# A change to a kernel

A Trainium2 kernel in raw Bass. Each change is traced through the code before it is run; then its result is given, and at the end why.

## The inputs

The reference program's inputs, by name, type and shape:

~~~text
x: float32 [8, 256, 256]
ctx_1024: float32 [8, 256, 256]
fside_Bx1xSxS2_0: float32 [8, 1, 256, 256]
L0_attn_in_proj_w: float32 [256, 1288]
L0_attn_conv_weight: float32 [768, 1, 4]
L0_attn_conv_bias: float32 [768]
L0_attn_dt_bias: float32 [8]
L0_attn_A_log: float32 [8]
L0_attn_D_param: float32 [8]
L0_attn_norm_weight: float32 [512]
L0_attn_out_proj_w: float32 [512, 256]
L0_xattn_Wq: float32 [1024, 256]
L0_xattn_Wk: float32 [1024, 256]
L0_xattn_Wv: float32 [1024, 256]
L0_xattn_Wo: float32 [256, 1024]
L0_ffn_g1: float32 [256]
L0_ffn_g2: float32 [256]
L0_ffn_wq: float32 [256, 256]
L0_ffn_wk: float32 [256, 64]
L0_ffn_wv: float32 [256, 64]
L0_ffn_wo: float32 [256, 256]
L0_ffn_gate: float32 [256, 4]
L0_ffn_w1: float32 [4, 256, 768]
L0_ffn_w2: float32 [4, 768, 256]
L0_ffn_w3: float32 [4, 256, 768]
~~~

## The kernel

This version passes the check below. Parts that the changes do not touch are left out, as marked.

~~~python
from contextlib import ExitStack
import numpy as np
import concourse.bass as bass
from concourse import mybir
F32 = mybir.dt.float32
I32 = mybir.dt.int32
FR = mybir.dt.float32r
ALU = mybir.AluOpType
ACT = mybir.ActivationFunctionType
AX_X = mybir.AxisListType.X
P = 128
B, S, D = 8, 256, 256
# ... lines 13 to 17 left out
QT = S // P
# ... lines 19 to 23 left out
XH, XD = 16, 64
XI = XH * XD
ET = XI // P
AH, AKV, AD = 16, 4, 16
# ... lines 28 to 41 left out
SW = SLOTS + SLOTS % 2
# ... lines 43 to 61 left out
def semaphores(nc, ctx, stage, names):
    return {n: ctx.enter_context(nc.semaphore(f"{stage}_{n}")) for n in names.split()}
# ... lines 64 to 133 left out
def part_low(dve, out, psum, high, scale=None):
    return dve.scalar_tensor_tensor(out=out, in0=psum, scalar=1.0 if scale is None else scale,
                                    in1=high.bitcast(F32), op0=ALU.mult, op1=ALU.subtract)
# ... lines 137 to 143 left out
def load_weights(nc, ctx, I, W, RAWS, K, XN, ps, stored):
# ... lines 145 to 150 left out
    with ExitStack() as own:
# ... lines 152 to 155 left out
        high, low = W["win"]
# ... lines 157 to 172 left out
        def _(act):
# ... lines 174 to 177 left out
            act.activation(high[:, :, CONV], raw[:, :, CONV], ACT.Copy).then_inc(s["win_high"], 1)
            act.wait_ge(s["win_gate_in"], 16)
            act.activation(high[:, :, GATE], raw[:, :, GATE], ACT.Copy).then_inc(s["win_high"], 1)
            act.wait_ge(s["const_in"], 16)
            act.activation(K["identr"][:], K["const"][:, C_ID:C_ID + P], ACT.Copy).then_inc(s["identity_rounded"], 1)
            act.wait_ge(s["small_in"], 144)
            act.activation(K["alog"][:], K["alog"][:], ACT.Exp).then_inc(s["alog_exp"], 1)
            for k in range(KD):
                act.wait_ge(s["x_turned"], k + 1)
                part_high(act, K["uh"][:, k, :], ps[k][:]).then_inc(s["x_high"], 1)
        @block.vector
        def _(dve):
# ... lines 190 to 192 left out
            for i, cols in enumerate((CONV, GATE)):
                dve.wait_ge(s["win_high"], i + 1)
                dve.tensor_tensor(low[:, :, cols], raw[:, :, cols], high[:, :, cols].bitcast(F32),
                                  ALU.subtract).then_inc(s["win_low"], 1)
            for k in range(KD):
                dve.wait_ge(s["x_high"], k + 1)
                part_low(dve, K["ul"][:, k, :], ps[k][:], K["uh"][:, k, :]).then_inc(s["x_low"], 1)
# ... lines 200 to 206 left out
def project_values(pe, bank, n, context, W):
    t, half = n // 2, n % 2
    for k in range(KD):
        ins = split_matmul(pe, bank[:], [x[:, k, t * P:(t + 1) * P] for x in context],
                           [w[:, k, half * 512:(half + 1) * 512] for w in W["wv"]], k == 0, k == KD - 1)
    return ins
def gate_logits(pe, bank, K, W, ready):
    (hh, hl), gate = K["h"], W["gate"]
    for t in range(GT):
        for k in range(KD):
            ins = split_matmul(pe, bank[:, t * NE:(t + 1) * NE], [x[:, k, t * P:(t + 1) * P] for x in (hh, hl)],
# ... lines 218 to 220 left out
def project_dt(pe, bank, K, W):
    for k in range(KD):
        ins = split_matmul(pe, bank[0:NH, :], [w[:, k, PROJ - NH:PROJ] for w in W["win"]],
                           (K["uh"][:, k, :], K["ul"][:, k, :]), k == 0, k == KD - 1)
    return ins
def project_conv(pe, bank, n, K, W):
    w0 = DI + ORDER[n] * P
    for k in range(KD):
        ins = split_matmul(pe, bank[:], [w[:, k, w0:w0 + P] for w in W["win"]],
                           (K["uh"][:, k, :], K["ul"][:, k, :]), k == 0, k == KD - 1)
    return ins
def project_gate(pe, bank, t, K, W):
    for k in range(KD):
        ins = split_matmul(pe, bank[:], (K["uh"][:, k, t * P:(t + 1) * P], K["ul"][:, k, t * P:(t + 1) * P]),
                           [w[:, k, 0:DI] for w in W["win"]], k == 0, k == KD - 1)
    return ins
def stage_mamba(nc, ctx, g, I, W, RAWS, K, XN, XG, CX, ps, s, w, last):
    with ExitStack() as own:
        def sb(name, shape, dt=F32):
            return own.enter_context(nc.sbuf_tensor(f"a_{name}{g}", shape, dt))
# ... lines 241 to 259 left out
        J, T, DB, YO, SM = ps[0:2], ps[2:4], ps[4:6], ps[6], ps[7]
# ... lines 261 to 263 left out
        upto, after = K["const"][:, C_UPTO:C_UPTO + P], K["const"][:, C_AFTER:C_AFTER + P]
        AHEAD = 2 if g else 0
# ... lines 266 to 310 left out
        def _(pe):
# ... lines 312 to 322 left out
            for n in range(AHEAD, CT):
# ... lines 324 to 326 left out
                if g:
                    if n == AHEAD:
                        gate_logits(pe, T[1], K, W, s["logits_ready"])
                elif n == 0:
                    turn_dt()
                elif n <= GT:
                    project_gate(pe, ZB[n - 1], n - 1, K, W).then_inc(s["z_projected"], 1)
            def front(t):
# ... lines 335 to 361 left out
                for i, bank in enumerate(DB):
                    if t:
                        pe.wait_ge(s["decays_exp"], 2 * t - 1 + i)
                    elif i == 0:
                        pe.wait_ge(s["z_gated"], GT)
                    ins = pe.matmul(bank[:], after, av[:, t % 2, i * HH:(i + 1) * HH, :], start=True, stop=True)
# ... lines 368 to 395 left out
            def project(t):
# ... lines 397 to 399 left out
                for k in range(XT):
                    ins = split_matmul(pe, OUT[t][:, 0:D], (yh[:, t, k, :], yl[:, t, k, :]),
# ... lines 402 to 419 left out
            for n in range(4):
                ins = project_values(pe, ps[n], n, [x[:].rearrange("p (k n) -> p k n", k=KD) for x in K["context"]], W)
# ... lines 422 to 424 left out
        def _(act):
            if g == 0:
                act.wait_ge(s["dt_projected"], 1)
            act.activation(dtf, SM[0:NH, :], ACT.Copy).then_inc(s["dt_copied"], 1)
            def masks(t):
# ... lines 430 to 432 left out
                for h in range(NH):
                    ins = act.activation(av[:, t % 2, h, :], upto, ACT.Copy, scale=a[:, t, h:h + 1])
                ins.then_inc(s["decays_masked"], 1)
            for n in range(CT + 1):
                if n < CT:
                    f = ORDER[n]
                    if n >= AHEAD:
                        act.wait_ge(s["conv_projected"], n + 1 - AHEAD)
# ... lines 441 to 444 left out
                if g and n == CT:
                    act.wait_ge(s["logits_ready"], 1)
                    act.activation(K["logits"][:, (g - 1) * GT:g * GT, :], T[1][:, 0:GT * NE].rearrange("p (t e) -> p t e", e=NE),
                                   ACT.Copy).then_inc(s["logits_copied"], 1)
# ... lines 449 to 454 left out
                if 2 <= n < GT + 2:
                    t = n - 2
                    if t >= AHEAD:
                        act.wait_ge(s["z_projected"], t + 1 - AHEAD)
                    act.activation(zg[:, t, :], ZB[t][:], ACT.Silu).then_inc(s["z_gated"], 1)
            def high(t):
                act.wait_ge(s["y_turned"], t + 1)
                part_high(act, yh[:, t].rearrange("p k n -> p (k n)"), T[t % 2][:]).then_inc(s["y_high"], 1)
# ... lines 463 to 467 left out
            def split_high(i):
                n, k = SPLIT[i]
                act.wait_ge(*((w["wout_scaled"], 1) if n == "wout" else (w[f"{n}_in"], 16)))
                act.activation(piece_of(W[n][0], n, k, SIZE[n]), piece_of(RAWS[n], n, k, SIZE[n]),
                               ACT.Copy).then_inc(w["mamba_high"], 1)
            for t in range(GT):
                if t >= 2:
                    act.wait_ge(s["y_product"], t - 1)
                for j, bank in enumerate(DB):
                    act.wait_ge(s["decay_sums_half"], 2 * t + j + 1)
                    act.activation(lm[:, t % 2, j * HH:(j + 1) * HH, :], bank[:], ACT.Exp).then_inc(s["decays_exp"], 1)
# ... lines 479 to 484 left out
                if t >= 2:
                    squares(t - 2)
                    high(t - 2)
            squares(GT - 2)
            high(GT - 2)
            act.wait_ge(s["next_ctx"], 16)
            act.wait_ge(s["y_product"], GT)
            act.activation(context_high[:], CX[0][:].rearrange("p k n -> p (k n)"), ACT.Copy).then_inc(s["context_high"], 1)
            squares(GT - 1)
            high(GT - 1)
        @block.vector
        def _(dve):
            ch = Chain(dve, s["chain"])
            def convolve(n):
# ... lines 499 to 502 left out
                for k in range(1, TAPS):
                    if k > 1:
                        ch.sync()
                    ins = dve.scalar_tensor_tensor(out=out[:, :, k:], in0=src[:, :, 0:S - k],
# ... lines 507 to 529 left out
            def heads(ap):
                return ap.rearrange("p (h d) -> p h d", h=NH)
            def wide(ap):
                return ap.unsqueeze(2).to_broadcast([P, NH, HD])
            def front(t):
# ... lines 535 to 544 left out
                dve.tensor_tensor(heads(xd[:, t % 2, :]), heads(T[t % 2][:]), wide(dt[:, t, :]), ALU.mult).then_inc(s["x_times_dt"], 1)
            def decays(t):
# ... lines 547 to 549 left out
                if t % QT:
# ... lines 551 to 554 left out
                    dve.tensor_tensor(heads(xdd[:]), heads(xd[:, (t - 1) % 2, :]), wide(dec[:, t - 1, :]),
                                      ALU.mult).then_inc(s["x_decayed"], 1)
            def mid(t):
# ... lines 558 to 562 left out
                if t % QT:
                    dve.wait_ge(s["state_product"], t // QT + 1)
                    dve.wait_ge(s["chunk_decays_exp"], t + 1)
                    dve.tensor_tensor(heads(yo), heads(YO[:]), wide(dec[:, t, :]), ALU.mult).then_inc(s["state_part"], 1)
# ... lines 567 to 571 left out
            def low(t):
                dve.wait_ge(s["y_high"], t + 1)
                part_low(dve, yl[:, t].rearrange("p k n -> p (k n)"), T[t % 2][:],
                         yh[:, t].rearrange("p k n -> p (k n)")).then_inc(s["y_low"], 1)
            for i in range(GT + 1):
                if i < GT:
                    if i == 0:
                        if g == 0:
                            dve.wait_ge(w["wout_in"], 16)
                            dve.tensor_tensor(RAWS["wout"][:], RAWS["wout"][:],
                                              K["nw"][:].unsqueeze(2).to_broadcast([P, XT, D]),
# ... lines 583 to 592 left out
                if i >= 2:
                    low(i - 2)
            dve.wait_ge(s["y_squares"], GT)
            inverse_root(dve, ch, rs[:], ss[:], DI * SSM_EPS, (nt[:, 0], nt[:, 1], nt[:, 2]))
            low(GT - 1)
            for t in range(GT):
                dve.wait_ge(s["out_projected"], t + 1)
                dve.scalar_tensor_tensor(out=XG[:, t, :], in0=OUT[t][:, 0:D], scalar=rs[:, t:t + 1],
# ... lines 601 to 609 left out
def stage_cross(nc, ctx, g, W, RAWS, K, XN, XG, CX, KL, ps, s, w, last):
    with ExitStack() as own:
        def sb(name, shape, dt=F32):
            return own.enter_context(nc.sbuf_tensor(f"b_{name}{g}", shape, dt))
# ... lines 614 to 619 left out
        c = [e[:].rearrange("p (k n) -> p k n", k=KD) for e in (eh, el)]
        qst, kst = sb("qst", [P, 2, 2, GN], FR), sb("kst", [P, 2, 2, GN], FR)
        ql, kh, kl = sb("ql", [P, GN], FR), sb("kh", [P, GN], FR), sb("kl", [P, GN], FR)
        klst = KL
        va = sb("va", [P, GT, XH, XD])
        AHEAD, PB = 3, 4
        pp = sb("pp", [P, PB, QT, S])
# ... lines 627 to 638 stand in the diff
        def heads(part, j):
            if j < ET // 2:
                return first_heads[:, part, j, :]
            if j < ET // 2 + KD:
# ... lines 643 to 649 stand in the diff
            if n % 4 == 1 and n // 4 + 2 < ET:
                return n // 4 + 2, 0
            if n % 4 == 3 and n // 4 + 3 < ET:
                return n // 4 + 3, 1
            return None
        def tokens(b, qt):
            return slice((b * QT + qt) * P, (b * QT + qt + 1) * P)
# ... lines 657 to 661 left out
        def _(sp):
            clear(sp, last)
            for j in range(ET):
# ... lines 665 to 667 left out
                for hp in range(2):
                    for rows in own_rows:
                        sp.dma_start(kst[rows, j % 2, hp, :].bitcast(F32),
                                     kh[own_rows[hp], :].bitcast(F32)).then_inc(MK[j % 2], 16)
                sp.wait_ge(s["k_low"], j + 1)
                for hp in range(2):
                    for rows in own_rows:
                        sp.dma_start(klst[j % 2][rows, hp, :].bitcast(F32),
                                     kl[own_rows[hp], :].bitcast(F32)).then_inc(ML[j % 2], 16)
                sp.wait_ge(s["q_low"], j + 1)
                for hp in range(2):
                    sp.dma_start(qst[own_rows[1 - hp], j % 2, hp, :].bitcast(F32),
                                 ql[own_rows[hp], :].bitcast(F32)).then_inc(MQ[j % 2], 16)
        @block.gpsimd
        def _(pool):
            def normalise(n):
                pool.wait_ge(s["sums_inverted"], n + 1)
                pool.tensor_tensor(pp[:, n % PB], pp[:, n % PB], rc[:, n % PB].unsqueeze(2).to_broadcast([P, QT, S]),
                                   ALU.mult).then_inc(s["probs_normalised"], 1)
            for n in range(NHD):
                normalise(n)
                if n % 4 == 3 and n // 4 < len(SPLIT):
                    i = n // 4
                    name, k = SPLIT[i]
                    pool.wait_ge(w["cross_high"], i + 1)
                    pool.tensor_tensor(piece_of(W[name][1], name, k, SIZE[name]), piece_of(RAWS[name], name, k, SIZE[name]),
                                       piece_of(W[name][0], name, k, SIZE[name]).bitcast(F32),
                                       ALU.subtract).then_inc(w["cross_low"], 1)
# ... lines 696 to 710 stand in the diff
                                       [a[:, k, :] for a in x], k == 0, k == KD - 1)
                ins.then_inc(s["qk_projected"], 1)
            def scores(n):
                u, hp = n // 2, n % 2
                j, b = u // 2, u % 2
                if b == 0 and hp == 0:
                    pe.wait_ge(MQ[j % 2], 32 * (j // 2 + 1))
                    pe.wait_ge(MK[j % 2], 64 * (j // 2 + 1))
                    pe.wait_ge(ML[j % 2], 64 * (j // 2 + 1))
                if n >= 3:
                    pe.wait_ge(s["scores_masked"], 2 * (n - 2))
                for qt in range(QT):
                    out = S3[n % 3][:, qt * S:(qt + 1) * S]
                    pe.matmul(out, qst[:, j % 2, hp, tokens(b, qt)], klst[j % 2][:, hp, b * S:(b + 1) * S],
                              start=True, stop=False)
                    ins = pe.matmul(out, qst[:, j % 2, hp, tokens(b, qt)], kst[:, j % 2, hp, b * S:(b + 1) * S],
                                    start=False, stop=True)
                ins.then_inc(s["scores_ready"], 1)
            def turn(n):
# ... lines 730 to 732 left out
                else:
                    pe.wait_ge((s["q_low"], s["k_low"])[n], 2)
                for kt in range(QT):
                    for qt in range(QT):
                        ins = pe.transpose(T2[n % 2][:, kt * S + qt * P:kt * S + (qt + 1) * P],
                                           pp[:, n % PB, qt, kt * P:(kt + 1) * P], ident)
                ins.then_inc(s["probs_turned"], 1)
            def values(u):
# ... lines 741 to 762 stand in the diff
                if k == ET - 1:
                    ins.then_inc(s["out_projected"], 1)
            for t in range(GT):
                for k in range(KD):
                    ins = pe.transpose(T2[k][:, t * P:(t + 1) * P], XN[:, t, k * P:(k + 1) * P], ident)
            ins.then_inc(s["x_turned"], 1)
            project(0, 1)
# ... lines 770 to 777 left out
            pe.wait_ge(s["v_placed_by_scalar"], NV - 2)
            pe.wait_ge(s["v_placed_by_vector"], 2)
            project(2, 1)
            for n in range(AHEAD):
                scores(n)
            for n in range(NHD + 1):
                if n + AHEAD < NHD:
                    scores(n + AHEAD)
                if n == NHD:
# ... lines 787 to 790 left out
                if n < NHD:
                    turn(n)
                if next_projection(n):
                    project(*next_projection(n))
                if 24 <= n < 31:
                    project_out(0, n - 24)
                if NHD - 2 <= n < NHD:
                    project_out(1, 2 * (n - NHD + 2))
                    project_out(1, 2 * (n - NHD + 2) + 1)
            project_out(1, 6)
            project_out(0, 7)
            project_out(1, 7)
# ... lines 803 to 809 stand in the diff
                               ACT.Copy).then_inc(s["v_placed_by_scalar"], 1)
            def place(j, which):
                act.wait_ge(s["qk_projected"], projected(j, which))
                if which == 0:
                    if j >= 2:
                        act.wait_ge(s["scores_ready"], 4 * (j - 1))
                    for hp, r in enumerate(own_rows):
                        ins = act.activation(qst[r, j % 2, hp, :], bank_of(j, which)[r, :], ACT.Copy)
                    ins.then_inc(s["q_high"], 1)
                else:
                    if j:
                        act.wait_ge(MK[(j - 1) % 2], 64 * ((j - 1) // 2 + 1))
                        act.wait_ge(s["k_low"], j)
                    act.activation(kh[:], bank_of(j, which)[:], ACT.Copy).then_inc(s["k_high"], 1)
            def high(u):
                j, b = u // 2, u % 2
# ... lines 826 to 832 stand in the diff
                    act.wait_ge(s["values_ready"], n // 2)
                act.activation(pt[:, 0, :], T2[0][:], ACT.Copy).then_inc(s["probs_placed_by_scalar"], 1)
            place_v(0)
            act.wait_ge(s["x_turned"], 1)
            for k in range(KD):
                part_high(act, uh[:, k, :], T2[k][:]).then_inc(s["x_high"], 1)
            place(0, 1)
# ... lines 840 to 843 left out
            place_v(4)
            place_v(6)
            place(1, 0)
            place(1, 1)
            for n in range(NHD + AHEAD + 2):
                if n < NHD:
                    for qt in range(QT):
# ... lines 851 to 856 stand in the diff
                    place_probs(n - AHEAD)
                if n >= AHEAD and next_projection(n - AHEAD):
                    place(*next_projection(n - AHEAD))
                if n % 4 == 3 and n // 4 < len(SPLIT):
                    i = n // 4
                    name, k = SPLIT[i]
# ... lines 863 to 875 stand in the diff
            def masked(n):
                b = n // 2 % 2
                dve.wait_ge(s["scores_ready"], n + 1)
                if n >= PB:
                    dve.wait_ge(s["probs_turned"], n - PB + 1)
                for qt in range(QT):
                    dve.tensor_tensor_reduce(out=pp[:, n % PB, qt, :], in0=S3[n % 3][:, qt * S:(qt + 1) * S],
                                             in1=mask[:, b * QT + qt, :], scale=-1.0, scalar=3e38, op0=ALU.add,
                                             op1=ALU.min, accum_out=nm[:, n % PB, qt:qt + 1]).then_inc(s["scores_masked"], 1)
            def invert(n):
                dve.wait_ge(s["probs_exp"], 2 * (n + 1))
                dve.reciprocal(rc[:, n % PB], sums[:, n % PB]).then_inc(s["sums_inverted"], 1)
            def place(n):
                dve.wait_ge(s["probs_turned"], n + 1)
                if n >= 2:
                    dve.wait_ge(s["values_ready"], n // 2)
                dve.tensor_copy(pt[:, 1, :], T2[1][:]).then_inc(s["probs_placed_by_vector"], 1)
# ... lines 893 to 899 stand in the diff
                    dve.wait_ge(s["q_high"], j + 1)
                    if j:
                        dve.wait_ge(MQ[(j - 1) % 2], 32 * ((j - 1) // 2 + 1))
                    for hp, r in enumerate(own_rows):
                        ins = part_low(dve, ql[r, :], bank_of(j, which)[r, :], qst[r, j % 2, hp, :])
                    ins.then_inc(s["q_low"], 1)
                else:
                    dve.wait_ge(s["k_high"], j + 1)
                    if j:
                        dve.wait_ge(ML[(j - 1) % 2], 64 * ((j - 1) // 2 + 1))
                    part_low(dve, kl[:], bank_of(j, which)[:], kh[:]).then_inc(s["k_low"], 1)
            for k in range(KD):
                dve.wait_ge(s["x_high"], k + 1)
                part_low(dve, ul[:, k, :], T2[k][:], uh[:, k, :]).then_inc(s["x_low"], 1)
            place_low(0, 1)
            place_low(0, 0)
            place_v(5)
            place_v(7)
            place_low(1, 0)
            place_low(1, 1)
            for n in range(NHD + AHEAD + 2):
                if n < NHD:
                    masked(n)
                if 1 <= n <= NHD:
# ... lines 924 to 935 stand in the diff
                dve.wait_ge(s["residual_added"], t + 1)
                moments(dve, ch, XG[:, t, :], st[:, t, :], mv[:, t, :])
            for t in range(GT):
                add(t)
            ch.sync()
def stage_attention(nc, ctx, g, I, W, K, XN, XG, RAW, rows_of, ps, s, weights_in, last):
    weights, at_rows, at_out = rows_of
    with ExitStack() as own:
        def sb(name, shape, dt=F32):
            return own.enter_context(nc.sbuf_tensor(f"c_{name}{g}", shape, dt))
# ... lines 946 to 948 left out
        xr = sb("xr", [P, GT, D])
# ... lines 950 to 956 left out
        ln = sb("ln", [P, GT, D])
        sq, ss, rs = sb("sq", [P, D]), sb("ss", [P, GT]), sb("rs", [P, GT])
# ... lines 959 to 978 left out
        BB, SB, TB, OB = ps[0], ps[1:4], ps[4:6], ps[6:8]
        RB = (*SB, OB[0])
        NHD = 2 * AH
        PER = 2 * REP
        NEXT = (NHD - 10, NHD - 6)
        block = own.enter_context(nc.Block())
        FIRST = 2
        KB, QB, VB = TB, (OB[0], BB), (OB[1], OB[1])
# ... lines 987 to 992 left out
        def rows(r):
            return K["const"][:, C_ROW + r:C_ROW + r + 1]
        def half(t, hf):
            return t[:, :, hf * 2 * P:(hf + 1) * 2 * P]
        def turned(bank):
            return bank[:].rearrange("p (k n) -> p k n", k=KD)
# ... lines 999 to 1016 left out
        def _(pool):
# ... lines 1018 to 1026 left out
            for hf in range(2):
                pool.wait_ge(s["first_q_placed"], hf + 1)
                for r in range(FIRST, REP):
                    pool.tensor_scalar(qv[:, 0, r, cols(hf)], first_q(hf), rows(r), None,
                                       ALU.mult).then_inc(s["q_masked"], 1)
            for m in range(1, AKV):
# ... lines 1033 to 1035 left out
                for r in range(REP):
                    pool.tensor_scalar(qv[:, m % 2, r, :], qb, rows(r), None,
                                       ALU.mult).then_inc(s["q_masked"], 1)
        @block.tensor
        def _(pe):
            keep_busy(pe, OB[1], K, 16)
            transposes_in(pe, xr, ident, TB, KD, s["y_normed"], s["y_turned"])
            keep_busy(pe, OB[1], K, 10)
            pe.wait_ge(s["y_low"], KD)
            for t in range(GT):
                for k in range(KD):
                    ins = split_matmul(pe, ps[t][:, 0:AQKV], (uh[:, k, t * P:(t + 1) * P], ul[:, k, t * P:(t + 1) * P]),
# ... lines 1048 to 1059 left out
            def repeat_first(hf):
# ... lines 1061 to 1063 left out
                for part in range(2):
                    ins = pe.matmul(VB[hf][:, part * QT * P:(part + 1) * QT * P],
# ... lines 1066 to 1081 left out
            def scores(n):
# ... lines 1083 to 1097 left out
                else:
                    pe.wait_ge(s["scores_masked"], 2 * (n - 2))
                for qt in range(QT):
                    at, w = (b * QT + qt) * P, (qt + 1) * P
                    for part in range(2):
                        ins = pe.matmul(SB[n % 3][:, qt * P:qt * P + w], qv[:, m % 2, r, at:at + P],
                                        kv[:, m % 2, part, b * S:b * S + w], start=part == 0, stop=part == 1)
# ... lines 1105 to 1112 left out
            def values(n):
                u, hp = n // 2, n % 2
                b = where(n)[1]
                pe.wait_ge((s["probs_placed_by_scalar"], s["probs_placed_by_vector"])[n % 2], n // 2 + 1)
                if hp == 0 and u >= 2:
                    pe.wait_ge(s["heads_normalised"], u - 1)
                for qt, i, kt in ((0, 0, 0), (1, 1, 0), (1, 2, 1)):
                    at = (hp * QT + qt) * AKV * AVW
                    ins = pe.matmul(OB[u % 2][:, at:at + AKV * AVW], pt[:, n % 4, i * P:(i + 1) * P],
                                    v[:, b * QT + kt].rearrange("p a b -> p (a b)"), start=kt == 0, stop=kt == qt)
                ins.then_inc(s["values_ready"], 1)
            def turn_half(hf, src, bank, done):
                for k in range(KD):
                    for t in range(QT):
                        ins = pe.transpose(bank[:, (k * QT + t) * P:(k * QT + t + 1) * P],
# ... lines 1128 to 1131 left out
            keep_busy(pe, OB[1], K, 8)
# ... lines 1133 to 1140 left out
            for n in range(NHD + 1):
                if n + 2 < NHD:
                    scores(n + 2)
                if n < NHD:
# ... lines 1145 to 1159 left out
                if n == NHD - 2:
                    pe.wait_ge(s["heads_normalised"], (NHD - REP) // 2)
                    turn_half(0, ot, BB, s["heads_turned"])
            def project(t):
                pe.wait_ge(s["heads_low"], t // QT + 1)
                for k in range(KD):
                    ins = split_matmul(pe, RB[t][:, 0:D], (oh[:, k, t * P:(t + 1) * P], ol[:, k, t * P:(t + 1) * P]),
                                       [w[:, k, :] for w in W["awo"]], k == 0, k == KD - 1)
                ins.then_inc(s["out_projected"], 1)
            pe.wait_ge(s["scores_masked"], 2 * NHD)
            project(0)
            project(1)
            pe.wait_ge(s["heads_normalised"], NHD // 2)
            turn_half(1, ot, TB[0], s["heads_turned"])
            if g < NG - 1:
                pe.wait_ge(s["next_low"], KD)
                project_dt(pe, OB[1], K, W)
# ... lines 1177 to 1182 left out
            if g < NG - 1:
                project_conv(pe, RB[0], 1, K, W)
                project_gate(pe, RB[1], 0, K, W)
            else:
                keep_busy(pe, OB[1], K, 12)
            pe.wait_ge(s["h_normed"], GT)
            turn_half(1, xr, TB[0], s["h_turned"])
            if g < NG - 1:
                project_gate(pe, OB[0], 1, K, W).then_inc(s["next_projected"], 1)
                pe.wait_ge(s["next_projected"], 1)
        @block.scalar
        def _(act):
# ... lines 1195 to 1197 left out
            def split(t):
# ... lines 1199 to 1201 left out
                act.activation(ks[:, t, :, 0, :], k, ACT.Copy).then_inc(s["qk_high"], 1)
                act.activation(qs[:, t, :, 0, :], q, ACT.Copy).then_inc(s["qk_high"], 1)
            def copy_k(hf):
                act.wait_ge(s["k_turned"], hf + 1)
                act.activation(kT[:, cols(hf)], KB[hf][:, 0:QT * P], ACT.Copy).then_inc(s["k_copied"], 1)
            def mask_first(hf, r):
                act.wait_ge(s["first_q_built"], hf + 1)
                act.activation(qv[:, 0, r, cols(hf)], QB[hf][:, 0:QT * P], ACT.Copy, scale=rows(r)).then_inc(s["first_masked"], 1)
            def place_first_q(hf):
                act.wait_ge(s["first_q_built"], hf + 1)
                act.activation(first_q(hf), QB[hf][:, 0:QT * P], ACT.Copy).then_inc(s["first_q_placed"], 1)
            def place_first_kv(hf):
                act.wait_ge(s["first_kv_built"], hf + 1)
                act.activation(kv[:, 0, :, cols(hf)], VB[hf][:].rearrange("p (c n) -> p c n", c=2),
                               ACT.Copy).then_inc(s["first_kv_placed"], 1)
            def built(i):
                m, what = i // 3 + 1, i % 3
                act.wait_ge(s["built_ready"], i + 1)
                if what == 0:
                    act.wait_ge(s["q_masked"], 2 * (REP - FIRST) + REP * (m - 1))
                    ins = act.activation(qb, BB[:], ACT.Copy)
                else:
                    if m >= 2:
                        act.wait_ge(s["scores_ready"], PER * (m - 1))
                    ins = act.activation(kv[:, m % 2, what - 1, :], BB[:], ACT.Copy)
# ... lines 1227 to 1241 left out
            for n in range(NHD + 1):
                if n < NHD:
                    act.wait_ge(s["scores_masked"], 2 * n + 1)
                    act.activation(pp[:, n % 4, 0:P], pp[:, n % 4, 0:P], ACT.Exp, bias=nm[:, n % 4, 0:1],
                                   scale=-1.0).then_inc(s["probs_exp"], 1)
                    act.wait_ge(s["scores_masked"], 2 * n + 2)
                    act.activation(pp[:, n % 4, P:NB * P], pp[:, n % 4, P:NB * P], ACT.Exp, bias=nm[:, n % 4, 1:2],
                                   scale=-1.0).then_inc(s["probs_exp"], 1)
                if n >= 1 and n % 2:
# ... lines 1251 to 1254 left out
                    act.activation(pt[:, place % 4, :], TB[place % 2][:, 0:NB * P], ACT.Copy).then_inc(s["probs_placed_by_scalar"], 1)
# ... lines 1256 to 1261 left out
                if n == NHD - 1:
                    act.wait_ge(s["heads_turned"], 1)
                    part_high(act, half(oh, 0), turned(BB)).then_inc(s["heads_high"], 1)
# ... lines 1265 to 1271 left out
            part_high(act, half(oh, 1), turned(TB[0])).then_inc(s["heads_high"], 1)
# ... lines 1273 to 1275 left out
            for hf in range(2):
                act.wait_ge(s["h_turned"], hf + 1)
                for k in range(KD):
                    part_high(act, half(oh, hf)[:, k, :], turned(TB[1 - hf])[:, k, :], K["g2"][:, k:k + 1]).then_inc(s["h_high"], 1)
        @block.vector
        def _(dve):
# ... lines 1282 to 1293 left out
            for k in range(KD):
                dve.wait_ge(s["y_high"], k + 1)
                part_low(dve, ul[:, k, :], TB[k][:], uh[:, k, :], K["g1"][:, k:k + 1]).then_inc(s["y_low"], 1)
# ... lines 1297 to 1300 left out
            for t in range(GT):
                dve.wait_ge(s["qkv_projected"], t + 1)
                src, a, b = halves(ps[t][:, 0:NR * AD]), halves(ra[:, t % 2]), halves(rb[:, t % 2])
# ... lines 1304 to 1312 left out
                dve.tensor_copy(v[:, t, :, 0:AD],
                                ps[t][:, NR * AD:AQKV].rearrange("p (h d) -> p h d", d=AD)).then_inc(s["v_copied"], 1)
            def masked(n):
# ... lines 1316 to 1318 left out
                for qt in range(QT):
                    w = slice(qt * P, qt * P + (qt + 1) * P)
                    dve.tensor_tensor_reduce(out=pp[:, n % 4, w], in0=SB[n % 3][:, w], in1=causal[:, (QT - 1 - qt) * P:QT * P],
                                             scale=-AD ** -0.5, scalar=3e38, op0=ALU.add, op1=ALU.min,
                                             accum_out=nm[:, n % 4, qt:qt + 1]).then_inc(s["scores_masked"], 1)
# ... lines 1324 to 1328 left out
            def normalise(u):
# ... lines 1330 to 1332 left out
                src = OB[u % 2][:, 0:2 * QT * AKV * AVW].rearrange("p (h q d) -> p h q d", h=2, q=QT)
# ... lines 1334 to 1338 left out
            def next_norm(step):
# ... lines 1340 to 1343 left out
                elif step == GT:
# ... lines 1345 to 1347 left out
                elif step == GT + 1:
                    root_first(dve, ch, rstn[:], tmp)
                elif step == GT + 2:
# ... lines 1351 to 1355 left out
            for n in range(NHD + 3):
                if n < NHD:
# ... lines 1358 to 1360 left out
                if n - 3 in NEXT:
                    k = NEXT.index(n - 3)
                    dve.wait_ge(s["next_high"], k + 1)
                    part_low(dve, ul[:, k, :], BB[:], uh[:, k, :]).then_inc(s["next_low"], 1)
                if 1 <= n <= NHD and (n - 1) % 2:
# ... lines 1366 to 1368 left out
                if n == NHD:
                    dve.wait_ge(s["heads_high"], 1)
                    part_low(dve, half(ol, 0), turned(BB), half(oh, 0)).then_inc(s["heads_low"], 1)
            def add(t):
                dve.wait_ge(s["out_projected"], t + 1)
                dve.wait_ge(s["layer_norm_ready"], t + 1)
                dve.tensor_tensor(ln[:, t, :], ln[:, t, :], RB[t][:, 0:D], ALU.add).then_inc(s["h_ready"], 1)
# ... lines 1376 to 1378 left out
            def norm(hf):
                dve.wait_ge(s["h_squares"], QT * (hf + 1))
                two = slice(hf * QT, (hf + 1) * QT)
                inverse_root(dve, ch, rs[:, two], ss[:, two], D * RMS_EPS, (nt[:, 0, two], nt[:, 1, two], nt[:, 2, two]))
                for t in range(hf * QT, (hf + 1) * QT):
                    dve.tensor_scalar(xr[:, t, :], ln[:, t, :], rs[:, t:t + 1], float(D) ** 0.5,
                                      ALU.mult, ALU.mult).then_inc(s["h_normed"], 1)
            def low(hf):
                dve.wait_ge(s["h_high"], (hf + 1) * KD)
                for k in range(KD):
                    part_low(dve, half(ol, hf)[:, k, :], turned(TB[1 - hf])[:, k, :], half(oh, hf)[:, k, :],
                             K["g2"][:, k:k + 1]).then_inc(s["h_low"], 1)
            add(0)
            add(1)
            dve.wait_ge(s["heads_high"], 2)
            part_low(dve, half(ol, 1), turned(TB[0]), half(oh, 1)).then_inc(s["heads_low"], 1)
# ... lines 1395 to 1405 left out
def stage_experts(nc, ctx, I, K, W, RAW, normed_rows, out, at_stage, ps, s, stored):
    with ExitStack() as own:
        def sb(name, shape, dt=F32):
            return own.enter_context(nc.sbuf_tensor("e_" + name, shape, dt))
# ... lines 1410 to 1426 left out
        ids, which = sb("ids", [P, SW], I32), sb("which", [P, SW], I32)
# ... lines 1428 to 1438 left out
        upto, after = K["const"][:, C_UPTO:C_UPTO + P], K["const"][:, C_AFTER:C_AFTER + P]
# ... lines 1440 to 1490 left out
        def _(pe):
# ... lines 1492 to 1524 left out
            def turn_hidden(n):
# ... lines 1526 to 1529 left out
                for m in range(HT):
                    bank, c = (HT0, m * P) if m < 4 else (HT1, (m - 4) * P)
# ... lines 1532 to 1567 left out
        def _(act):
            act.wait_ge(s["logits_ready"], 1)
            act.activation(lg[:, NT - GT:NT, :], LG[:, 0:GT * NE].rearrange("p (t e) -> p t e", e=NE),
                           ACT.Copy).then_inc(s["logits_copied"], 1)
# ... lines 1572 to 1575 left out
            for i in range(len(PIECES)):
                act.activation(piece(wh, i), piece(RAW, i), ACT.Copy).then_inc(s["weights_high"], 1)
                if i == 5:
                    act.wait_ge(s["chosen"], 2)
                    act.activation(ch_[:], comb[:], ACT.Copy).then_inc(s["weights_rounded"], 1)
# ... lines 1581 to 1585 left out
            for n in range(SLOTS + 1):
# ... lines 1587 to 1589 left out
                if n:
# ... lines 1591 to 1593 left out
                    act.activation(hh[:, (n - 1) % 2, 0:4].rearrange("p a b -> p (a b)"), HT0[:], ACT.Copy).then_inc(s["hidden_high"], 1)
                    act.wait_ge(s["hidden_turned"], 2 * n)
                    act.activation(hh[:, (n - 1) % 2, 4:HT].rearrange("p a b -> p (a b)"), HT1[:, 0:END],
                                   ACT.Copy).then_inc(s["hidden_high"], 1)
# ... lines 1598 to 1603 left out
        def _(dve):
# ... lines 1605 to 1696 left out
            def gated(n, bank, cols, silu_, done):
                dve.wait_ge(silu_, n + 1)
                dve.tensor_tensor(p3[:, n % 2, cols], th[:, n % 2, cols], bank, ALU.mult).then_inc(done, 1)
# ... lines 1700 to 1704 left out
            def scale_rows(n):
# ... lines 1706 to 1708 left out
                dve.tensor_scalar(ys[:, n % 2, :], DN[n % 2][:, 0:D], ws[:, n:n + 1], None, ALU.mult).then_inc(s["rows_scaled"], 1)
# ... lines 1710 to 1751 left out
def decoder_layer(nc, I, out):
    with ExitStack() as ctx:
        def sb(name, shape, dt=F32):
            return ctx.enter_context(nc.sbuf_tensor(name, shape, dt))
        ps = [ctx.enter_context(nc.psum_tensor(f"bank{i}", [P, 512], F32)) for i in range(8)]
# ... lines 1757 to 1764 left out
        with ExitStack() as attn:
            sA = semaphores(nc, attn, "a", SEM_A)
            sB = semaphores(nc, attn, "b", SEM_B)
            def sb(name, shape, dt=F32):
                return attn.enter_context(nc.sbuf_tensor(name, shape, dt))
            at_weights = nc.sbuf_base
            W = {"gate": gate}
            RAWS = {"gate": nc.alloc_sbuf_tensor_at("raw_gate", [P, KD, NE], F32, offset=at_gate_low)}
            for n, shape in (("win", [P, KD, PROJ]), ("wout", [P, XT, D]), ("wq", [P, KD, XI]), ("wk", [P, KD, XI]),
# ... lines 1774 to 1776 left out
                high = sb(n + "_high", shape, FR)
# ... lines 1778 to 1805 left out
def kernel(x, ctx_1024, fside_Bx1xSxS2_0, L0_attn_in_proj_w, L0_attn_conv_weight, L0_attn_conv_bias, L0_attn_dt_bias,
# ... lines 1807 to 1812 left out
    def rows(w):
# ... lines 1814 to 1837 left out
    I = {n: nc.dram_tensor(f"in_{n}", a.shape, F32, kind="ExternalInput").ap()
                           for n, a in ((n, arrays[f"in_{n}"]) for n in laid)}
# ... lines 1840 to 1843 left out
~~~

## The check

Each version is built for the chip and then run in the instruction-level simulator with its race detector on. The run must end, and the outputs must be finite and agree with the reference within bounds. A version can fail by a data race, a semaphore race, a deadlock, NaN or inf, wrong values, a read of memory that it has not written, or a refusal by the build. The simulator fills memory that was never written with NaN and refuses most reads of bytes that still belong to an earlier tile.

## Change 1, to the kernel above

~~~diff
--- before.py
+++ after.py
@@ -627,12 +627,14 @@
         nm, sums, rc = sb("nm", [P, PB, QT]), sb("sums", [P, PB, QT]), sb("rc", [P, PB, QT])
         pt = sb("pt", [P, 2, 2 * S])
         first_heads = sb("first_heads", [P, 2, ET // 2, GN], FR)
-        PJ, S3, T2, O2 = ps[0], ps[1:4], ps[4:6], ps[6:8]
+        PJ, S3, T2 = (ps[0], ps[7]), ps[1:4], ps[4:6]
+        OB = ps[6]
+        VB = (PJ[0], *S3)
         ident = K["const"][:, C_ID:C_ID + P]
         NU = ET * 2
         NHD = 2 * NU
         NV = GT * 2
-        RB = [bank[:, i * D:(i + 1) * D] for bank in (PJ, S3[2]) for i in range(QT)]
+        RB = [bank[:, i * D:(i + 1) * D] for bank in PJ for i in range(QT)]
         SIZE = {n: W[n][0].shape[1] * W[n][0].shape[2] for n in LATE}
         SPLIT = pieces([n for n in LATE if n not in IN_MAMBA], SIZE) if g == 0 else []
         block = own.enter_context(nc.Block())
@@ -643,7 +645,7 @@
                 return (eh, el)[part][:, (j - ET // 2) * GN:(j - ET // 2 + 1) * GN]
             return K[("uh", "ul")[part]][:, j - ET // 2 - KD, :]
         def bank_of(j, which):
-            return (*O2, *T2)[2 * j + which] if j < 2 else PJ
+            return (ps[6], PJ[1], *T2)[2 * j + which] if j < 2 else PJ[which]
         def projected(j, which):
             return 2 * j + which + 1 if j == 1 else 2 * j + (1 - which) + 1
         def next_projection(n):
@@ -696,15 +698,14 @@
         @block.tensor
         def _(pe):
             def project_v(n):
-                bank = (PJ, *S3)[n % 4]
+                bank = VB[n % 4]
                 pe.wait_ge(s["v_placed_by_scalar"], n - 3)
                 project_values(pe, bank, n, c, W).then_inc(s["v_projected"], 1)
             def project(j, which):
-                if j >= 2:
-                    if which == 0:
-                        pe.wait_ge(s["k_low"], j + 1)
-                    elif j >= 3:
-                        pe.wait_ge(s["q_low"], j)
+                if j == 2:
+                    pe.wait_ge(*((s["v_placed_by_scalar"], NV - 2) if which == 0 else (s["k_low"], 1)))
+                elif j > 2:
+                    pe.wait_ge(s[("q_low", "k_low")[which]], j)
                 w, x = (W["wq"], (uh, ul)) if which == 0 else (W["wk"], c)
                 for k in range(KD):
                     ins = split_matmul(pe, bank_of(j, which)[:], [a[:, k, j * P:(j + 1) * P] for a in w],
@@ -741,22 +742,19 @@
                 j, b = u // 2, u % 2
                 for hp in range(2):
                     pe.wait_ge(PT[hp], u + 1)
-                if u >= 2:
-                    pe.wait_ge(s["heads_low"], u - 1)
+                if u:
+                    pe.wait_ge(s["heads_low"], u)
                 for kt in range(QT):
                     for hp, rows in enumerate(own_rows):
-                        ins = pe.matmul(O2[u % 2][rows, 0:S], va[:, b * QT + kt, 2 * j + hp, :],
+                        ins = pe.matmul(OB[rows, 0:S], va[:, b * QT + kt, 2 * j + hp, :],
                                         pt[:, hp, kt * S:(kt + 1) * S], start=kt == 0, stop=kt == QT - 1)
                 ins.then_inc(s["values_ready"], 1)
             def project_out(b, k):
                 pe.wait_ge(s["heads_low"], 2 * k + b + 1)
                 if k == 0:
-                    if b:
-                        pe.wait_ge(s["scores_masked"], 2 * (NHD - 2))
-                    else:
-                        pe.wait_ge(s["q_low"], ET)
-                        if g == 0:
-                            pe.wait_ge(w["cross_low"], 2)
+                    pe.wait_ge(s[("q_low", "k_low")[b]], ET)
+                    if g == 0 and b == 0:
+                        pe.wait_ge(w["cross_low"], 2)
                 for i, t in enumerate(range(b * QT, (b + 1) * QT)):
                     ins = split_matmul(pe, RB[t], [heads(part, k)[:, t * P:(t + 1) * P] for part in range(2)],
                                        [w[:, k, :] for w in W["wo"]], k == i == 0, k == ET - 1 and i == QT - 1)
@@ -803,7 +801,7 @@
         @block.scalar
         def _(act):
             def place_v(n):
-                t, half, bank = n // 2, n % 2, (PJ, *S3)[n % 4]
+                t, half, bank = n // 2, n % 2, VB[n % 4]
                 if n >= 4:
                     act.wait_ge(s["v_projected"], n - 3)
                 act.activation(va[:, t, half * 8:half * 8 + 8, :], bank[:].rearrange("p (h d) -> p h d", h=8),
@@ -826,7 +824,7 @@
                 act.wait_ge(s["values_ready"], u + 1)
                 if j >= ET // 2:
                     act.wait_ge(s["qk_projected"], projected(ET - 1, 1 if j < ET // 2 + KD else 0))
-                act.activation(heads(0, j)[:, b * S:(b + 1) * S], O2[u % 2][:, 0:S], ACT.Copy).then_inc(s["heads_high"], 1)
+                act.activation(heads(0, j)[:, b * S:(b + 1) * S], OB[:, 0:S], ACT.Copy).then_inc(s["heads_high"], 1)
             def place_probs(n):
                 act.wait_ge(s["probs_turned"], n + 1)
                 if n >= 2:
@@ -851,6 +849,8 @@
                         act.wait_ge(s["scores_masked"], 2 * n + qt + 1)
                         act.activation(pp[:, n % PB, qt, :], pp[:, n % PB, qt, :], ACT.Exp, bias=nm[:, n % PB, qt:qt + 1],
                                        scale=-1.0, accum_out=sums[:, n % PB, qt:qt + 1]).then_inc(s["probs_exp"], 1)
+                if n >= 5 and n % 2:
+                    high((n - 5) // 2)
                 if n == 1:
                     place(2, 1)
                 if n >= AHEAD and n - AHEAD < NHD and (n - AHEAD) % 2 == 0:
@@ -863,13 +863,11 @@
                     act.wait_ge(w[f"{name}_in"], 16)
                     act.activation(piece_of(W[name][0], name, k, SIZE[name]), piece_of(RAWS[name], name, k, SIZE[name]),
                                    ACT.Copy).then_inc(w["cross_high"], 1)
-                if n >= 6 and n % 2 == 0:
-                    high((n - 6) // 2)
         @block.vector
         def _(dve):
             ch = Chain(dve, s["chain"])
             def place_v(n):
-                t, half, bank = n // 2, n % 2, (PJ, *S3)[n % 4]
+                t, half, bank = n // 2, n % 2, VB[n % 4]
                 dve.wait_ge(s["v_projected"], n - 3)
                 dve.tensor_copy(va[:, t, half * 8:half * 8 + 8, :],
                                 bank[:].rearrange("p (h d) -> p h d", h=8)).then_inc(s["v_placed_by_vector"], 1)
@@ -893,7 +891,7 @@
             def low(u):
                 j, b = u // 2, u % 2
                 dve.wait_ge(s["heads_high"], u + 1)
-                part_low(dve, heads(1, j)[:, b * S:(b + 1) * S], O2[u % 2][:, 0:S],
+                part_low(dve, heads(1, j)[:, b * S:(b + 1) * S], OB[:, 0:S],
                          heads(0, j)[:, b * S:(b + 1) * S]).then_inc(s["heads_low"], 1)
             def place_low(j, which):
                 if which == 0:
@@ -924,12 +922,12 @@
                     invert(n - 1)
                 if n == 3:
                     place_low(2, 1)
+                elif n > AHEAD and next_projection(n - AHEAD - 1):
+                    place_low(*next_projection(n - AHEAD - 1))
                 if n >= AHEAD and n - AHEAD < NHD and (n - AHEAD) % 2:
                     place(n - AHEAD)
-                if n >= AHEAD and next_projection(n - AHEAD):
-                    place_low(*next_projection(n - AHEAD))
-                if n >= 6 and n % 2 == 0:
-                    low((n - 6) // 2)
+                if n >= 5 and n % 2:
+                    low((n - 5) // 2)
             def add(t):
                 dve.wait_ge(s["out_projected"], t // QT + 1)
                 dve.tensor_tensor(XG[:, t, :], XG[:, t, :], RB[t], ALU.add).then_inc(s["residual_added"], 1)
~~~

### Trace

1. The diff in order.
 - Banks: `PJ` becomes (ps[0], ps[7]), `OB` is ps[6] alone, `VB` is ps[0..3], and `RB` moves from ps[0]/ps[3] to ps[0]/ps[7].
 - `bank_of`: j<2 gives ps[6], ps[7], ps[4], ps[5]; later j gives ps[0] for q and ps[7] for k.
 - `project_v` and both `place_v`: bank named through `VB`.
 - `project`: new waits on `v_placed_by_scalar`, `k_low`, `q_low`.
 - `values`: writes `OB`, waits `heads_low` >= u from u=1.
 - `project_out`: waits `q_low` or `k_low` >= ET.
 - scalar `high` and vector `low`: read `OB`, run at odd n from 5. `high` moves ahead of the `place` calls.
 - vector `place_low`: one trip later, ahead of `place`.

2. Sizes. ET=8, QT=2, NU=16, NHD=32, NV=8, AHEAD=3. `next_projection` gives 1:(2,0), 3:(3,1), 5:(3,0), 7:(4,1), ... 19:(7,1), 21:(7,0). The early `bank_of` values equal the old O2/T2 banks, and `VB` equals the old tuple, which also matches `project_values(pe, ps[n], n, ...)` at the end of mamba.

3. Can `project` overwrite ps[7] too soon? (2,1) waits `k_low` >= 1. That is incremented by `place_low(0,1)`, which first waits `k_high`, so both readers of (0,1) are done. (3,1) waits `k_low` >= 3, the read of (2,1); (7,1) waits >= 7, the read of (6,1). Each count names the previous occupant of the bank.

4. Can it overwrite ps[0] too soon? (2,0) waits `v_placed_by_scalar` >= 6. The scalar engine places v tiles 0 to 4 and 6, six in all, and vector takes 5 and 7; ps[0] held tiles 0 and 4, both scalar. (3,0) waits `q_low` >= 3, the read of (2,0), and (7,0) waits >= 7. `place_low(j,0)` waits `q_high`, so the scalar read is covered as well.

5. Is ps[6] safe with a single output bank? `values(1)` waits `heads_low` >= 1, so `low(0)` has finished; `low` waits `heads_high`, so `high(0)` has too. `values(15)` waits 15. `values(0)` follows the q read of (0,0): `turn(0)` earlier on the tensor queue waits `q_low` >= 2. `high(u+1)` waits `values_ready` >= u+2, which needs `low(u)`, so scalar and vector never read ps[6] together. The Trainium skill's PSUM page makes that matter, because even two reads of one bank and quadrant by different engines raise a collision.

6. Does the tighter `values` wait close a cycle? The lines that call `values` are left out (787 to 790); the call precedes `turn(n)`, and `values(u)` needs both turned heads, so its trip is 2u+2 at the earliest. Take u=1, tensor trip 4. It needs `low(0)` at vector trip 5, which first runs `masked(5)`, fed by `scores(5)` at tensor trip 2. `high(0)` at scalar trip 5 needs `values(0)` from trip 2 and the exps of head 5. `values(0)` needs `place_probs(0)` at scalar 3 and `place(1)` at vector 4. All precede. Middle, u=8 at trip 18: `low(7)` at vector 19 needs `scores(19)`, issued at trip 16. Also clear.

7. Does the later `place_low` starve the scores? `scores(4j)` runs at tensor trip 4j-3 and waits `MQ`, which follows `q_low` j+1. `place_low(j,0)` is at vector trip 4j-3. For j=3: vector 9 needs `scores(9)` from trip 6, `invert(8)`, and `q_high` from scalar 8; none needs tensor trip 9. For k, (3,1) is placed at vector 7, before trip 9. `project(3,0)` at tensor 5 needs `place_low(2,0)` at vector 5, whose `masked(5)` rests on trip 2. `project(3,1)` at tensor 3 needs `place_low(2,1)` at vector 3, whose `scores(3)` is from trip 0.

8. Does moving `high` ahead of the placements block the scalar queue? `high(8)` (j=4) at scalar 21 waits `qk_projected` >= 15, which is (7,1) at tensor 19. That needs `k_low` 7 from vector 19, itself fed by scalar 18. `turn(19)` needs exps of head 19 and placements of head 17 at vector 20, none after scalar 21. j=6 at scalar 29 needs count 16, from trip 21. `place_probs(n-3)` already needs the same `values_ready` count as the preceding `high`, (n-3)/2, so no new condition is added there.

9. SBUF overwrites under the new order. `heads(0,4)` writes eh, read by v and k projections; count 15 is the last k projection in order. `heads(0,6)` writes the K["uh"] rows, after count 16. `place(j,0)` still waits `scores_ready` 4(j-1) before refilling `qst`, and `ql`, `kl` still wait `MQ`, `ML`. The removed k wait in `project(j,0)` protected the shared ps[0], a sharing that is gone.

10. `project_out`. (0,0) at tensor 24 waits `q_low` >= 8: `place_low(7,0)` is at vector 25, which needs `scores(25)` from trip 22, `invert(24)` from scalar 24, and `q_high` 8 from scalar 24. None waits on tensor 24's later lines. (1,0) at trip 30 waits `k_low` 8, from vector 23. Each batch fills its own bank with one starting matmul (`k == i == 0`); the second half-bank finds cleared bits, which the Trainium skill's PSUM page allows for disjoint columns. `cross_low` >= 2 is still waited before the first use of wo.

11. The tail. Odd trips 5 to 35 give u=0..15 in both `high` and `low`, within range(37). `values(15)` needs `low(14)` at vector 33 and `place(31)` at vector 34; `high(15)` at scalar 35 follows. (1,7) waits `heads_low` 16 from vector 35. `out_projected` rises for batch 0, then 1, matching `t // QT + 1`.

12. Stage crossing. Vector now reads ps[7] last in `add(2)` and `add(3)`, while attention's tensor queue starts with `keep_busy(pe, OB[1], ...)` on ps[7]. Is that ordered? The stages rest on the block boundary throughout: `place_v(0)` reads ps[0] without a wait, and SBUF is reused between stages. `add` waits `residual_added` t+1 before `moments`, and `ch.sync()` ends the vector block, so those reads complete before it.

13. Weighing. No wait count is off by one and no cycle appears; the new operands are PSUM reads by scalar and vector and matmul outputs of one bank. The riskiest new access is `values(u)` refilling the sole ps[6], closed by `pe.wait_ge(s["heads_low"], u)`. The remaining doubt is the left-out lines. The forecast is a pass.

Verdict before the run: it passes the check (chance of passing: 88 in 100).

### Result

The version passed the check.

## Why change 1 passed

A near version failed with a data race:

~~~text
PsumBankConflict: PSUM bank conflict (core 0): Activation READ(bank6) and the earlier PE WRITE(bank6) both use PSUM bank 6, partitions 0-31, and nothing orders them: the earlier instruction is PE instruction #382 and engine Activation is only synchronized with PE instructions through #375.
Prior Instruction I-1379 :  PE Matmult out=[dt.float32@bank6_set+256:[[512, 64], [1, 256]]] in=[dt.float32@b_pt0_set+256:[[1024, 128], [1, 256]], dt.float32@b_va0_set+3072:[[4096, 128], [1, 64]]] start_tensor_calc=False stop_tensor_calc=True tile_size=(128, 64) tile_position=(0, 0) 
[cut]
~~~

From that version to this one (the hunks that bear on the fault; 4 others are left out):

~~~diff
--- before.py
+++ after.py
@@ -629,5 +629,5 @@
         first_heads = sb("first_heads", [P, 2, ET // 2, GN], FR)
         PJ, S3, T2 = (ps[0], ps[7]), ps[1:4], ps[4:6]
-        O2 = ps[6][:, 0:S], ps[6][:, S:2 * S]
+        OB = ps[6]
         VB = (PJ[0], *S3)
         ident = K["const"][:, C_ID:C_ID + P]
@@ -743,9 +743,9 @@
                 for hp in range(2):
                     pe.wait_ge(PT[hp], u + 1)
-                if u >= 2:
-                    pe.wait_ge(s["heads_low"], u - 1)
+                if u:
+                    pe.wait_ge(s["heads_low"], u)
                 for kt in range(QT):
                     for hp, rows in enumerate(own_rows):
-                        ins = pe.matmul(O2[u % 2][rows, :], va[:, b * QT + kt, 2 * j + hp, :],
+                        ins = pe.matmul(OB[rows, 0:S], va[:, b * QT + kt, 2 * j + hp, :],
                                         pt[:, hp, kt * S:(kt + 1) * S], start=kt == 0, stop=kt == QT - 1)
                 ins.then_inc(s["values_ready"], 1)
@@ -825,5 +825,5 @@
                 if j >= ET // 2:
                     act.wait_ge(s["qk_projected"], projected(ET - 1, 1 if j < ET // 2 + KD else 0))
-                act.activation(heads(0, j)[:, b * S:(b + 1) * S], O2[u % 2], ACT.Copy).then_inc(s["heads_high"], 1)
+                act.activation(heads(0, j)[:, b * S:(b + 1) * S], OB[:, 0:S], ACT.Copy).then_inc(s["heads_high"], 1)
             def place_probs(n):
                 act.wait_ge(s["probs_turned"], n + 1)
~~~

`OB` is now the only output bank of `values`, so the place most likely to break is the tensor engine refilling ps[6] while scalar `high` or vector `low` still reads it. `if u:` with `pe.wait_ge(s["heads_low"], u)` closes this. `values(u)` starts only after `low(u-1)` has finished, and `low(u-1)` itself waits `heads_high` >= u, so `high(u-1)` has finished too. In the other direction, `high(u)` waits `values_ready` >= u+1 and `low(u)` waits `heads_high` >= u+1.

The near version put two outputs in the halves of ps[6] and waited only `heads_low` >= u-1, from u=2. `values(1)` therefore had no such wait and could write the second half while the first was read. The message shows that write: output offset 256 in bank6 is the odd half, and `va` offset 3072 is token tile 3, head 0, hence j=0, b=1, u=1. The Activation read is likely `high(0)`, ordered after the PE only through #375, while the write is #382.

The deciding rule is in the message and agrees with the Trainium skill's PSUM page: two engines on one bank and 32-partition quadrant must be ordered, even at disjoint columns. Halves of a bank are not two buffers.

The trace in hindsight. The forecast was right. Step 5 decided it: it ran `values(1)` against `heads_low` >= 1 and chained `low` back to `high`, which is the order the near version lacked. Step 4's claim that scalar places tiles 1 to 3, step 6's position of the `values` call, and step 8's reuse wait in `turn(19)` rest on left-out lines. Step 12 takes the block boundary as an ordering without a printed line for it. The simulator pass settles these for the simulated run, including the absence of a cycle from the tighter wait; nothing was shown on a chip (not run).

To carry over. When a change moves two alternating PSUM outputs into one bank, check that each new write waits for every other engine's last read of that bank, not merely of the same columns.
